# A change to a kernel

A Trainium2 kernel in raw Bass. Each change is traced through the code before it is run; then its result is given, and at the end why.

## The inputs

The reference program's inputs, by name, type and shape:

~~~text
x: float32 [10000, 512]
src: int32 [10000]
dst: int32 [10000]
L0_gnn_w: float32 [512, 1024]
L0_ffn_Wr: float32 [512, 8]
L0_ffn_br: float32 [8]
L0_ffn_W1: float32 [8, 512, 64]
L0_ffn_b1: float32 [8, 64]
L0_ffn_W2: float32 [8, 64, 512]
L0_ffn_b2: float32 [8, 512]
~~~

## The kernel

This version passes the check below. Parts that the changes do not touch are left out, as marked.

~~~python
from contextlib import ExitStack
import concourse.bass as bass
from concourse import mybir
from concourse.bass import OrderedEngineSet
F32 = mybir.dt.float32
F32R = mybir.dt.float32r
F16 = mybir.dt.float16
I32 = mybir.dt.int32
ALU = mybir.AluOpType
ACT = mybir.ActivationFunctionType
AX = mybir.AxisListType
P = 128
ITEMS = 2
TRIP = ITEMS * P
UNROLL = 4
EPS = 1e-5
MSG_SCALE = 2048.0
TIE = 1e-38
NORM_STEPS = 2
EDGE_STEPS = 10
NORM2_STEPS = 6
ROUTE_STEPS = 10
def tile_of(k, c):
    return UNROLL * k + c
def uses(k, c, slots):
    return UNROLL // slots * k + c // slots
def moe_gnn_kernel(nc, x, edges, dst, w_gnn, w_router, b_router, w1, b1, w2, b2, out):
    N, D = x.shape
    E = dst.shape[0]
    KC = D // P
    X = b_router.shape[0]
    F = w1.shape[1] // X
    H = X * F
    TILES = -(-N // P)
    TAIL = N - (TILES - 1) * P
    EC = -(-E // P)
    EP = E // EC
    ER = E - EP * EC
    ALL_ITEMS = -(-E // P)
    E_PAD = E + TRIP
    SP_ = 99
    SC = (E - 1) // SP_
    assert SP_ * SC == E - 1 and D == 4 * P and H == D and X == 8
    assert P == 1 << 7
    edge_list = nc.dram_tensor("edge_list", (E_PAD, 2), I32, kind="Internal").ap()
    deg_rows = nc.dram_tensor("deg_rows", (TILES, P + 1), F32, kind="Internal").ap()
    ctx = ExitStack()
    with ctx:
        def sb(name, shape, dt=F32):
            return ctx.enter_context(nc.sbuf_tensor(name, shape, dt))
        def pb(name, dt=F32):
            return ctx.enter_context(nc.psum_tensor(name, [P, 512], dt))
        def sem(name):
            return ctx.enter_context(nc.semaphore(name))
# ... lines 55 to 57 left out
        wg_lo = sb("wg_lo", [P, 2 * KC, D], F32R)
        w1_hi = sb("w1_hi", [P, KC, H], F32R)
        w1_lo = sb("w1_lo", [P, KC, H], F32R)
        w2_hi = sb("w2_hi", [P, KC, D], F32R)
        w2_lo = sb("w2_lo", [P, KC, D], F32R)
# ... lines 63 to 94 left out
        before = sb("before", [TILES, 2 * TILES])
# ... lines 96 to 106 left out
        plan = sb("plan", [1, 2, TILES], I32)
# ... lines 108 to 131 left out
        xn2 = sb("xn2", [P, D])
        x2t_hi = sb("x2t_hi", [P, KC, P], F32R)
        x2t_lo = sb("x2t_lo", [P, KC, P], F32R)
        lgt = sb("lgt", [2 * X, P])
        lg = sb("lg", [P, X])
# ... lines 137 to 161 left out
        z_ps = [pb("z0_ps"), pb("z1_ps")]
        h_ps = pb("h_ps")
        y_ps = pb("y_ps")
        t2_ps = pb("t2_ps")
# ... lines 166 to 175 left out
        s_pre = sem("vector_setup")
# ... lines 177 to 208 left out
        s_x2t = sem("x2_transposed")
        s_x2hi = sem("x2t_hi_ready")
        s_x2lo = sem("x2t_lo_ready")
        s_lgt = sem("logits_done")
        s_lgc = sem("logits_copied")
        s_lg = sem("logits_transposed")
        s_rt = sem("route_steps")
        s_exp = sem("exp_ready")
        s_gt = sem("gate_transposed")
        s_gtc = sem("gate_rows_ready")
        s_h = sem("hidden_done")
        s_hg = sem("hidden_gated")
        s_ht = sem("hidden_transposed")
# ... lines 222 to 227 left out
        def f32(ap):
            return ap.bitcast(F32)
        def at_least(eng, s, value):
            if not isinstance(value, int) or value > 0:
                eng.wait_ge(s, value)
        def wait_apart(eng, *waits):
            for s, n in waits:
                at_least(eng, s, n)
            eng.sem_inc(s_apart, 1)
        def periods(eng, period):
            first, last = 3, 3 + (TILES - 4 - 3) // UNROLL * UNROLL
            for u in range(-3, first):
                period(0, u)
            with nc.Fori(0, (last - first) // UNROLL, engines=OrderedEngineSet([eng.engine]), hint_back_edge=True) as k:
                for i in range(UNROLL):
                    period(k, first + i)
            for u in range(last, TILES + 1):
                period(0, u)
        def known(k, c):
            looped = not isinstance(k, int)
            return [looped or 0 <= c + i < TILES for i in (-1, 0, 1, 2, 3)]
        def items_to(eng, further, v):
            return 0 if isinstance(v, int) and v == 0 else eng.snap(further) + v
        def buffer_free(n, a, first):
            return n if first else n - 1
        def more_items(eng, v, items, count, second, further, pairs, two_items):
            with eng.If(items > 1):
                second(1 if count == 0 else eng.snap(further) + (v + 1))
                eng.reg_add(further, further, 1)
                with eng.If(items > 2):
                    with eng.Fori(2, items, 2) as j:
                        two_items(j, eng.snap(further) + (v + 1), None if pairs is None else eng.snap(pairs))
                        eng.reg_add(further, further, 2)
                        if pairs is not None:
                            eng.reg_add(pairs, pairs, 1)
        def rows_of(k, c):
            return P if not isinstance(k, int) or c < TILES - 1 else TAIL
        @block.sync
        def _(sync):
            sync.wait_ge(s_const, 1)
            sync.dma_start(dst_all[0:EP, :], dst[0:EP * EC].rearrange("(p c) -> p c", c=EC)).then_inc(s_dst, 16)
            sync.dma_start(dst_a[:, :], dst[0:E - 1].rearrange("(p c) -> p c", c=SC)).then_inc(s_pairs, 16)
            sync.dma_start(dst_b[:, :], dst[1:E].rearrange("(p c) -> p c", c=SC)).then_inc(s_pairs, 16)
            sync.dma_start(edge_list[0:E, :].rearrange("(q r) c -> q (r c)", q=16),
                           edges.rearrange("(q r) c -> q (r c)", q=16)).then_inc(s_list, 16)
            sync.wait_ge(s_const, 3)
            sync.dma_start(edge_list[E:E_PAD, :].rearrange("(p r) c -> p r c", p=P),
                           pad_rows[:, :, :]).then_inc(s_list, 16)
            wg_v = w_gnn.rearrange("(c p) n -> p c n", p=P)
            sync.dma_start(w_stage[:, 0:KC, :], wg_v[:, 0:KC, :]).then_inc(s_wg[0], 16)
            def load_x(k, c):
                n = rows_of(k, c)
                sync.dma_start(x_in[0:n, c % 4, :], x[bass.ds(tile_of(k, c) * P, n), :]).then_inc(s_x[c % 4], 16)
            def load_edges(k, c):
                t, slot = tile_of(k, c), c % 2
                at_least(sync, s_raw[slot][1], 16 * uses(k, c, 2))
                start = sync.value_load(plan[0:1, 0, bass.ds(t, 1)], min_val=0, max_val=E)
                sync.dma_start(edge[:, slot, :, :],
                               edge_list[bass.ds(start, TRIP), :].rearrange("(a p) c -> p a c", a=ITEMS)
                               ).then_inc(s_edge[slot], 16)
                sync.dma_start(rdeg[:, slot, :], deg_rows[bass.ds(t, 1), :].broadcast_to((P, P + 1))
                               ).then_inc(s_rdeg[slot], 16)
            for t in range(4):
                load_x(0, t)
            sync.dma_start(w_stage[:, KC:2 * KC, :], wg_v[:, KC:2 * KC, :]).then_inc(s_wg[1], 16)
            sync.wait_ge(s_wlo, KC)
            sync.dma_start(w_stage[:, 0:KC, :], w1.rearrange("(c p) n -> p c n", p=P)).then_inc(s_w1, 16)
            sync.wait_ge(s_wlo, 2 * KC)
            sync.dma_start(w_stage[:, KC:2 * KC, :], w2.rearrange("(c p) n -> p c n", p=P)).then_inc(s_w2, 16)
            sync.wait_ge(s_pre, 24)
            sync.dma_start(deg_rows[:, :], deg_tab[:, :]).then_inc(s_deg, 16)
            sync.wait_ge(s_deg, 16)
            sync.wait_ge(s_list, 32)
            def period(k, c):
                prev, cur, nx1, nx2, nx3 = known(k, c)
                u = tile_of(k, c)
                if nx3:
                    if prev:
                        sync.wait_ge(s_lgt, u)
                    elif nx1:
                        sync.wait_ge(s_mtlo, u + 2)
                    load_edges(k, c + 3)
                    if prev:
                        load_x(k, c + 3)
                if prev:
                    n = rows_of(k, c - 1)
                    sync.wait_ge(s_out, u)
                    sync.dma_start(out[bass.ds((u - 1) * P, n), :], o_sb[0:n, (c - 1) % 2, :]).then_inc(s_st[(c - 1) % 2], 16)
            periods(sync, period)
            sync.wait_ge(s_st[0], 16 * ((TILES + 1) // 2))
            sync.wait_ge(s_st[1], 16 * (TILES // 2))
        @block.gpsimd
        def _(pool):
# ... lines 321 to 347 left out
            chunks = [(wg_lo, wg_hi, c, c) for c in range(2 * KC)]
            chunks += [(w1_lo, w1_hi, c, c) for c in range(KC)] + [(w2_lo, w2_hi, c, KC + c) for c in range(KC)]
            for n, (lo, hi, c, at) in enumerate(chunks):
                pool.wait_ge(s_whi, n + 1)
                pool.tensor_tensor(lo[:, c, :], w_stage[:, at, :], f32(hi[:, c, :]), op=ALU.subtract).then_inc(s_wlo, 1)
            def gather(slot, edges_there):
                wait_apart(pool, (s_edge[slot], edges_there))
                for a in range(ITEMS):
                    pool.indirect_dma_start(
                        out=raw[:, slot, a, :], out_offset=None, in_=x[:, :],
                        in_offset=bass.IndirectOffsetOnAxis(ap=edge[:, slot, a, 0:1], axis=0),
                        bounds_check=N - 1, oob_is_err=False).then_inc(s_raw[slot][a], 16)
            further = pool.alloc_register("pool_further")
            pairs = pool.alloc_register("pool_pairs")
            pool.reg_mov(further, 0)
            pool.reg_mov(pairs, 0)
            def message_lo(n, a, first):
                pool.wait_ge(s_msg, n + 1)
                pool.wait_ge(s_mhi, n + 1)
                at_least(pool, s_sum, buffer_free(n, a, first))
                pool.tensor_tensor(msg_lo[:, a, :], msg[:, a, :], msg_hi[:, a, :], op=ALU.subtract).then_inc(s_mlo, 1)
            pool.wait_ge(s_pre, 24)
            def period(k, c):
                prev, cur, nx1, nx2, nx3 = known(k, c)
                if nx3:
                    gather((c + 3) % 2, 16 * (uses(k, c + 3, 2) + 1))
                if nx2:
                    v = tile_of(k, c + 2)
                    items = pool.value_load(plan[0:1, 1, bass.ds(v, 1)], min_val=1, max_val=ALL_ITEMS)
                    message_lo(items_to(pool, further, v), 0, True)
                    def two_items(j, n, turns):
                        start = pool.value_load(plan[0:1, 0, bass.ds(v, 1)], min_val=0, max_val=E)
                        row = pool.snap(nc.s_assert_within(start + j * P, min_val=0, max_val=E,
                                                           skip_runtime_bounds_check_because="a turn starts before the last edge"))
                        wait_apart(pool, (s_sum, n))
                        pool.dma_start(edge[:, 2, :, :],
                                       edge_list[bass.ds(row, TRIP), :].rearrange("(a p) c -> p a c", a=ITEMS)
                                       ).then_inc(s_edge[2], 16)
                        gather(2, (turns + 1) * 16)
                        for a in range(ITEMS):
                            message_lo(n + a, a, False)
                    more_items(pool, v, items, c + 2, lambda n: message_lo(n, 1, False), further, pairs, two_items)
            periods(pool, period)
        @block.scalar
        def _(act):
            act.wait_ge(s_const, 1)
            act.dma_start(dst_all[EP:EP + 1, 0:ER], dst[EP * EC:E].rearrange("(p c) -> p c", p=1)).then_inc(s_dst, 16)
            act.dma_start(wr_stage[:, :, :], w_router.rearrange("(c p) n -> p c n", p=P)).then_inc(s_small, 16)
            act.wait_ge(s_const, 8)
            act.dma_start(br16[0:X, :], b_router.rearrange("(p c) -> p c", c=1)).then_inc(s_small, 16)
            for i in range(3):
                act.dma_start(b2_stage[i * X:(i + 1) * X, :], b2[:, :]).then_inc(s_small, 16)
            for i in range(2):
                act.dma_start(b1_stage[i:i + 1, :], b1.rearrange("(p c) -> p c", p=1)).then_inc(s_small, 16)
            chunks = [(wg_hi, c, c, s_wg[c // KC]) for c in range(2 * KC)]
            chunks += [(w1_hi, c, c, s_w1) for c in range(KC)] + [(w2_hi, c, KC + c, s_w2) for c in range(KC)]
            for hi, c, at, s in chunks:
                act.wait_ge(s, 16)
                act.activation(hi[:, c, :], w_stage[:, at, :], ACT.Copy).then_inc(s_whi, 1)
            further = act.alloc_register("act_further")
            act.reg_mov(further, 0)
            def edge_rows(n, slot, a, first, tile=None):
                lanes = slice(1, 2) if tile is None else slice(0, 2)
                if tile is not None:
                    act.wait_ge(s_norm, NORM_STEPS * (tile[0] + 1))
                act.wait_ge(s_es, n * EDGE_STEPS + 4)
                act.activation(ln_v[:, lanes], mv[:, lanes, 1], ACT.Ln, bias=eps_col[:, 0:1]).then_inc(s_ln, 1)
                act.wait_ge(s_ln, n + 1)
                act.activation(guess[:, lanes], ln_v[:, lanes], ACT.Exp, scale=-0.5).then_inc(s_guess, 1)
                yield
                act.wait_ge(s_es, n * EDGE_STEPS + 10)
                if tile is not None:
                    at_least(act, s_xt, tile[0])
                    act.activation(xn[:, :], x_in[:, tile[1], :], ACT.Identity, bias=shift[:, 0:1],
                                   scale=scale[:, 0:1]).then_inc(s_xn, 1)
                yield
                at_least(act, s_mlo, buffer_free(n, a, first))
                act.activation(msg[:, a, :], raw[:, slot, a, :], ACT.Identity, bias=shift[:, 1:2],
                               scale=scale[:, 1:2]).then_inc(s_msg, 1)
                at_least(act, s_sum, buffer_free(n, a, first))
                act.activation(msg_hi[:, a, :], raw[:, slot, a, :], ACT.Identity, bias=shift[:, 1:2],
                               scale=scale[:, 1:2]).then_inc(s_mhi, 1)
                yield
            def item(n, slot, a):
                for _ in edge_rows(n, slot, a, False):
                    pass
            def two_items(j, n, turns):
                for a in range(ITEMS):
                    item(n + a, 2, a)
            def period(k, c):
                prev, cur, nx1, nx2, nx3 = known(k, c)
                u = tile_of(k, c)
                if nx2:
                    v = u + 2
                    items = act.value_load(plan[0:1, 1, bass.ds(v, 1)], min_val=1, max_val=ALL_ITEMS)
                if nx2:
                    rows = edge_rows(items_to(act, further, v), c % 2, 0, True, (v, (c + 2) % 4))
                    next(rows)
                    next(rows)
                if prev:
                    act.wait_ge(s_ht, u)
                    at_least(act, s_y, u - 1)
                    act.activation(ht_hi[:, :, :], t13_ps[:, :].rearrange("p (c n) -> p c n", c=KC), ACT.Copy).then_inc(s_hthi, 1)
                    act.wait_ge(s_gt, u)
                    act.activation(gt_rows[:, :], r_ps[0:3 * X, 256:256 + P], ACT.Copy).then_inc(s_gtc, 1)
                if cur:
                    act.wait_ge(s_n2, NORM2_STEPS * u + 2)
                    act.activation(ln_v2[:, :], mv2[:, 1:2], ACT.Ln, bias=eps_col[:, 0:1]).then_inc(s_ln2, 1)
                    act.wait_ge(s_ln2, u + 1)
                    act.activation(guess2[:, :], ln_v2[:, :], ACT.Exp, scale=-0.5).then_inc(s_guess2, 1)
                if nx2:
                    next(rows)
                if cur:
                    act.wait_ge(s_n2, NORM2_STEPS * u + 6)
                    at_least(act, s_x2t, u)
                    act.activation(xn2[:, :], x1[:, c % 2, :], ACT.Identity, bias=shift2[:, 0:1],
                                   scale=rstd2[:, 0:1]).then_inc(s_xn2, 1)
                if nx2:
                    more_items(act, v, items, c + 2, lambda n: item(n, c % 2, 1), further, None, two_items)
                if cur:
                    act.wait_ge(s_x2t, u + 1)
                    at_least(act, s_h, u)
                    act.activation(x2t_hi[:, :, :], t2_ps[:, :].rearrange("p (c n) -> p c n", c=KC), ACT.Copy).then_inc(s_x2hi, 1)
                if nx2:
                    act.wait_ge(s_xt, v + 1)
                    act.activation(xt_hi[:, :, :], t13_ps[:, :].rearrange("p (c n) -> p c n", c=KC), ACT.Copy).then_inc(s_xthi, 1)
                if cur:
                    act.wait_ge(s_lgt, u + 1)
                    act.activation(lgt[:, :], r_ps[0:2 * X, 0:P], ACT.Identity, bias=br16[:, 0:1]).then_inc(s_lgc, 1)
                if nx2:
                    act.wait_ge(s_sum, act.snap(further) + (v + 1))
                    at_least(act, s_z, u + 1)
                    act.activation(mt_hi[:, c % 2, :, :], m_ps[:, :].rearrange("p (c n) -> p c n", c=KC), ACT.Copy,
                                   scale=1.0 / MSG_SCALE).then_inc(s_mthi, 1)
                if cur:
                    act.wait_ge(s_rt, ROUTE_STEPS * u + 2)
                    act.activation(ex[:, :], lg[:, :], ACT.Exp, bias=neg_max[:, 0:1],
                                   accum_out=ex_sum[:, 0:1]).then_inc(s_exp, 1)
            act.wait_ge(s_small, 16 * 7)
            act.preload_act_table_set("natural_log_exp_and_others")
            act.wait_ge(s_pre, 24)
            periods(act, period)
        @block.tensor
        def _(pe):
            pe.wait_ge(s_pre, 7)
            for c in range(EC):
                last = nc.tensor.matmul(r_ps[0:TILES, 0:P], in_tile[:, c, :], in_node[:, c, :],
                                        start=(c == 0), stop=(c == EC - 1))
            last.then_inc(s_hist, 1)
            pe.wait_ge(s_const, 11)
            pe.wait_ge(s_pre, 12)
            nc.tensor.matmul(m_ps[0:1, 0:2 * TILES], count[:, :], before[:, :], start=True, stop=True).then_inc(s_span, 1)
            nc.tensor.matmul(m_ps[0:1, 256:257], fall[:, :], ones[0:SP_, 0:1], start=True, stop=True).then_inc(s_span, 1)
            further = pe.alloc_register("pe_further")
            pe.reg_mov(further, 0)
            def product(bank, hi, lo, w_hi, w_lo, w_from, start, stop):
                for c in range(KC):
                    nc.tensor.matmul(bank[:, :], hi[:, c, :], w_hi[:, w_from + c, :], start=start and c == 0, stop=False)
                    nc.tensor.matmul(bank[:, :], hi[:, c, :], w_lo[:, w_from + c, :], start=False, stop=False)
                    last = nc.tensor.matmul(bank[:, :], lo[:, c, :], w_hi[:, w_from + c, :], start=False,
                                            stop=stop and c == KC - 1)
                return last
            def sum_item(n, a, first):
                pe.wait_ge(s_mlo, n + 1)
                for c in range(KC):
                    for part in (msg_hi, msg_lo):
                        last = nc.tensor.matmul(m_ps[:, c * P:(c + 1) * P], part[:, a, c * P:(c + 1) * P],
                                                onehot[:, a, :], start=first and c == 0 and part is msg_hi,
                                                stop=False, skip_group_check=True)
                last.then_inc(s_sum, 1)
            def two_items(j, n, turns):
                for a in range(ITEMS):
                    sum_item(n + a, a, False)
            def transpose_rows(bank, rows):
                for c in range(KC):
                    last = nc.tensor.transpose(bank[:, c * P:(c + 1) * P], rows[:, c * P:(c + 1) * P], ident[:, :])
                return last
            def period(k, c):
                prev, cur, nx1, nx2, nx3 = known(k, c)
                u = tile_of(k, c)
                v = u + 2
                if nx2:
                    items = pe.value_load(plan[0:1, 1, bass.ds(v, 1)], min_val=1, max_val=ALL_ITEMS)
                if cur:
                    if isinstance(k, int) and c == 0:
                        pe.wait_ge(s_wlo, 2 * KC)
                    pe.wait_ge(s_mtlo, u + 1)
                    product(z_ps[c % 2], mt_hi[:, c % 2, :, :], mt_lo[:, c % 2, :, :], wg_hi, wg_lo, KC, False, True).then_inc(s_z, 1)
                if prev:
                    pe.wait_ge(s_hg, u)
                    transpose_rows(t13_ps, hid[:, :, :].rearrange("p x f -> p (x f)")).then_inc(s_ht, 1)
                    pe.wait_ge(s_rt, ROUTE_STEPS * u)
                    nc.tensor.transpose(r_ps[0:3 * X, 256:256 + P], gate_parts[:, :, :].rearrange("p a x -> p (a x)"),
                                        ident[:, :]).then_inc(s_gt, 1)
                if nx1:
                    if isinstance(k, int) and c == -1:
                        pe.wait_ge(s_wlo, KC)
                    pe.wait_ge(s_xtlo, u + 2)
                    at_least(pe, s_x1, u)
                    product(z_ps[(c + 1) % 2], xt_hi, xt_lo, wg_hi, wg_lo, 0, True, False).then_inc(s_zx, 1)
                if prev:
                    if isinstance(k, int) and c == 1:
                        pe.wait_ge(s_wlo, 4 * KC)
                    pe.wait_ge(s_htlo, u)
                    at_least(pe, s_out, u - 1)
                    pe.wait_ge(s_gtc, u)
                    nc.tensor.matmul(y_ps[:, :], gt_rows[:, :], b2_rows[:, :], start=True, stop=False)
                    product(y_ps, ht_hi, ht_lo, w2_hi, w2_lo, 0, False, True).then_inc(s_y, 1)
                if cur:
                    pe.wait_ge(s_xn2, u + 1)
                    at_least(pe, s_x2lo, u)
                    transpose_rows(t2_ps, xn2[:, :]).then_inc(s_x2t, 1)
                if nx2:
                    pe.wait_ge(s_xn, v + 1)
                    at_least(pe, s_htlo, u)
                    at_least(pe, s_xtlo, v)
                    transpose_rows(t13_ps, xn[:, :]).then_inc(s_xt, 1)
                    at_least(pe, s_mtlo, v)
                    sum_item(items_to(pe, further, v), 0, True)
                    more_items(pe, v, items, c + 2, lambda n: sum_item(n, 1, False), further, None, two_items)
                if cur:
                    if isinstance(k, int) and c == 0:
                        pe.wait_ge(s_wlo, 3 * KC)
                        pe.wait_ge(s_pre, 35)
                    at_least(pe, s_gtc, u)
                    for part, ready in ((x2t_hi, s_x2hi), (x2t_lo, s_x2lo)):
                        pe.wait_ge(ready, u + 1)
                        for c_ in range(KC):
                            last = nc.tensor.matmul(r_ps[0:2 * X, 0:P], wr[:, c_, :], part[:, c_, :],
                                                    start=(part is x2t_hi and c_ == 0), stop=(part is x2t_lo and c_ == KC - 1))
                    last.then_inc(s_lgt, 1)
                    at_least(pe, s_hg, u)
                    nc.tensor.matmul(h_ps[:, :], ones2[:, :], b1_rows[:, :], start=True, stop=False)
                    for c_ in range(KC):
                        if c_ == KC - 1:
                            pe.wait_ge(s_lgc, u + 1)
                        nc.tensor.matmul(h_ps[:, :], x2t_hi[:, c_, :], w1_hi[:, c_, :], start=False, stop=False)
                    nc.tensor.transpose(r_ps[:, 128:128 + 2 * X], lgt[:, :], ident[0:2 * X, 0:2 * X]).then_inc(s_lg, 1)
                    for c_ in range(KC):
                        nc.tensor.matmul(h_ps[:, :], x2t_hi[:, c_, :], w1_lo[:, c_, :], start=False, stop=False)
                        last = nc.tensor.matmul(h_ps[:, :], x2t_lo[:, c_, :], w1_hi[:, c_, :], start=False, stop=(c_ == KC - 1))
                    last.then_inc(s_h, 1)
            pe.wait_ge(s_pre, 24)
            periods(pe, period)
        @block.vector
        def _(dve):
            def upto(n):
                dve.wait_ge(s_pre, n)
            dve.wait_ge(s_const, 17)
            dve.wait_ge(s_dst, 32)
            dve.tensor_scalar(hi_i[:, :], dst_all[:, :], 7, None, op0=ALU.arith_shift_right).then_inc(s_pre, 1)
            dve.tensor_scalar(lo_i[:, :], dst_all[:, :], P - 1, None, op0=ALU.bitwise_and).then_inc(s_pre, 1)
            dve.tensor_copy(iota16[:, :], iota_i[:, :]).then_inc(s_pre, 1)
            upto(1)
            dve.tensor_copy(dst_tile[:, :], hi_i[:, :]).then_inc(s_pre, 1)
            upto(2)
            dve.tensor_copy(dst_node[:, :], lo_i[:, :]).then_inc(s_pre, 1)
            upto(5)
            dve.tensor_tensor(in_tile[:, :, :], dst_tile[:, :].unsqueeze(2).broadcast_to((P, EC, TILES)),
                              iota16[:, 0:TILES].unsqueeze(1).broadcast_to((P, EC, TILES)), op=ALU.is_equal).then_inc(s_pre, 1)
            dve.tensor_tensor(in_node[:, :, :], dst_node[:, :].unsqueeze(2).broadcast_to((P, EC, P)),
                              iota16[:, :].unsqueeze(1).broadcast_to((P, EC, P)), op=ALU.is_equal).then_inc(s_pre, 1)
            dve.tensor_copy(iota[:, :], iota_i[:, :]).then_inc(s_pre, 1)
            dve.tensor_copy(deg_tab[:, P:P + 1], base_i[:, :]).then_inc(s_pre, 1)
            dve.wait_ge(s_pairs, 32)
            dve.tensor_tensor(falls[:, :], dst_a[:, :], dst_b[:, :], op=ALU.is_gt).then_inc(s_pre, 1)
            upto(10)
            dve.tensor_reduce(fall[:, :], falls[:, :], axis=AX.X, op=ALU.add).then_inc(s_pre, 1)
            dve.wait_ge(s_hist, 1)
            dve.tensor_reduce(count[:, :], r_ps[0:TILES, 0:P], axis=AX.X, op=ALU.add).then_inc(s_pre, 1)
            dve.tensor_scalar(degree[:, :], r_ps[0:TILES, 0:P], 1.0, None, op0=ALU.max).then_inc(s_pre, 1)
            upto(13)
            dve.reciprocal(deg_tab[:, 0:P], degree[:, :]).then_inc(s_pre, 1)
            dve.wait_ge(s_span, 2)
            dve.tensor_copy(span[:, :, :], m_ps[0:1, 0:2 * TILES].rearrange("p (a t) -> p a t", a=2)).then_inc(s_pre, 1)
            dve.tensor_scalar(unsorted[:, :], m_ps[0:1, 256:257], 1.0, None, op0=ALU.min).then_inc(s_pre, 1)
            upto(16)
            dve.tensor_scalar(is_sorted[:, :], unsorted[:, :], -1.0, 1.0, op0=ALU.mult, op1=ALU.add).then_inc(s_pre, 1)
            dve.tensor_scalar(items_i[:, :], span[:, 1, :], float(P - 1), None, op0=ALU.add).then_inc(s_pre, 1)
            upto(18)
            dve.tensor_scalar(items_s[:, :], items_i[:, :], 7, None, op0=ALU.arith_shift_right).then_inc(s_pre, 1)
            upto(19)
            dve.tensor_scalar(items_f[:, :], items_s[:, :], 1.0, None, op0=ALU.max).then_inc(s_pre, 1)
            upto(20)
            dve.tensor_scalar(more[:, :], items_f[:, :], -1.0, float(ALL_ITEMS), op0=ALU.mult, op1=ALU.add).then_inc(s_pre, 1)
            upto(21)
            dve.scalar_tensor_tensor(more[:, :], more[:, :], unsorted[:, 0:1], items_f[:, :],
                                     op0=ALU.mult, op1=ALU.add).then_inc(s_pre, 1)
            dve.tensor_scalar(plan[:, 0, :], span[:, 0, :], is_sorted[:, 0:1], None, op0=ALU.mult).then_inc(s_pre, 1)
            upto(22)
            dve.tensor_copy(plan[:, 1, :], more[:, :]).then_inc(s_pre, 1)
            dve.wait_ge(s_small, 16 * 7)
            dve.tensor_copy(b2_hi[:, :].bitcast(F32R), b2_stage[:, :]).then_inc(s_pre, 1)
            dve.tensor_copy(b1_hi[:, :].bitcast(F32R), b1_stage[:, :]).then_inc(s_pre, 1)
            dve.tensor_copy(wr[:, :, 0:X], wr_stage[:, :, :]).then_inc(s_pre, 1)
            upto(27)
            dve.tensor_tensor(b2_lo[:, :], b2_stage[:, :], b2_hi[:, :], op=ALU.subtract).then_inc(s_pre, 1)
            dve.tensor_tensor(b1_lo[:, :], b1_stage[:, :], b1_hi[:, :], op=ALU.subtract).then_inc(s_pre, 1)
            dve.tensor_tensor(wr[:, :, X:2 * X], wr_stage[:, :, :], f32(wr[:, :, 0:X]), op=ALU.subtract).then_inc(s_pre, 1)
            dve.tensor_scalar(b2_hi[:, :], b2_hi[:, :], is_hi[:, 0:1], None, op0=ALU.mult).then_inc(s_pre, 1)
            dve.tensor_scalar(b1_hi[:, :], b1_hi[:, :], is_hi[0:2, 1:2], None, op0=ALU.mult).then_inc(s_pre, 1)
            upto(32)
            dve.scalar_tensor_tensor(b2_rows[:, :], b2_lo[:, :], is_lo[:, 0:1], b2_hi[:, :], op0=ALU.mult, op1=ALU.add).then_inc(s_pre, 1)
            dve.scalar_tensor_tensor(b1_rows[:, :], b1_lo[:, :], is_lo[0:2, 1:2], b1_hi[:, :], op0=ALU.mult, op1=ALU.add).then_inc(s_pre, 1)
            dve.tensor_copy(ones2[:, :], ones[0:2, :]).then_inc(s_pre, 1)
            dve.memset(weight[:, 0:1], 1.0 / MSG_SCALE).then_inc(s_pre, 1)
            upto(36)
            further = dve.alloc_register("dve_further")
            pairs = dve.alloc_register("dve_pairs")
            dve.reg_mov(further, 0)
            dve.reg_mov(pairs, 0)
            def edge_stats(n, slot, rd, a, loads):
                dve.wait_ge(s_edge[slot], loads)
                dve.tensor_scalar(rel[:, :], edge[:, slot, a, 1:2], rdeg[:, rd, P:P + 1], None,
                                  op0=ALU.subtract).then_inc(s_es, 1)
                dve.wait_ge(s_raw[slot][a], loads)
                dve.bn_stats(stat_e[:, :], raw[:, slot, a, :]).then_inc(s_es, 1)
            def edge_part(n, slot, rd, a, first, lanes, settle):
                base = n * EDGE_STEPS
                def step(i):
                    dve.wait_ge(s_es, base + i)
                step(1)
                at_least(dve, s_sum, buffer_free(n, a, first))
                dve.tensor_scalar(onehot[:, a, :], iota[:, :], rel[:, 0:1], None, op0=ALU.is_equal).then_inc(s_es, 1)
                wait_apart(dve, (s_es, base + 2))
                dve.bn_aggr(mv[:, 1, :], stat_e[:, :]).then_inc(s_es, 1)
                step(3)
                dve.scalar_tensor_tensor(weighted[:, :], onehot[:, a, :], 1.0, rdeg[:, rd, 0:P], op0=ALU.mult,
                                         op1=ALU.mult, accum_out=weight[:, 1:2]).then_inc(s_es, 1)
                settle()
                dve.wait_ge(s_guess, n + 1)
                dve.scalar_tensor_tensor(newton[:, lanes], guess[:, lanes], -0.5, guess[:, lanes],
                                         op0=ALU.mult, op1=ALU.mult).then_inc(s_es, 1)
                step(6)
                dve.scalar_tensor_tensor(newton[:, lanes], mv[:, lanes, 1], EPS, newton[:, lanes],
                                         op0=ALU.add, op1=ALU.mult).then_inc(s_es, 1)
                step(7)
                dve.scalar_tensor_tensor(rstd[:, lanes], newton[:, lanes], 1.5, guess[:, lanes],
                                         op0=ALU.add, op1=ALU.mult).then_inc(s_es, 1)
                step(8)
                at_least(dve, s_mhi, n)
                dve.scalar_tensor_tensor(scale[:, lanes], rstd[:, lanes], MSG_SCALE, weight[:, lanes],
                                         op0=ALU.mult, op1=ALU.mult).then_inc(s_es, 1)
                step(9)
                dve.scalar_tensor_tensor(shift[:, lanes], mv[:, lanes, 0], -1.0, scale[:, lanes],
                                         op0=ALU.mult, op1=ALU.mult).then_inc(s_es, 1)
            def period(k, c):
                prev, cur, nx1, nx2, nx3 = known(k, c)
                u = tile_of(k, c)
                v = u + 2
                def norm2(n):
                    if not cur:
                        return
                    base = NORM2_STEPS * u
                    if n == 0:
                        dve.wait_ge(s_z, u + 1)
                        dve.scalar_tensor_tensor(x1[:, c % 2, :], z_ps[c % 2][:, :], 0.0, x_in[:, c % 4, :],
                                                 op0=ALU.max, op1=ALU.add).then_inc(s_x1, 1)
                    elif n == 1:
                        dve.wait_ge(s_x1, u + 1)
                        dve.bn_stats(stat2[:, :], x1[:, c % 2, :]).then_inc(s_n2, 1)
                    elif n == 2:
                        wait_apart(dve, (s_n2, base + 1))
                        dve.bn_aggr(mv2[:, :], stat2[:, :]).then_inc(s_n2, 1)
                    elif n == 3:
                        dve.wait_ge(s_n2, base + 2)
                        dve.wait_ge(s_guess2, u + 1)
                        dve.scalar_tensor_tensor(newton2[:, :], guess2[:, :], -0.5, guess2[:, :],
                                                 op0=ALU.mult, op1=ALU.mult).then_inc(s_n2, 1)
                    elif n == 4:
                        dve.wait_ge(s_n2, base + 3)
                        dve.scalar_tensor_tensor(newton2[:, :], mv2[:, 1:2], EPS, newton2[:, :],
                                                 op0=ALU.add, op1=ALU.mult).then_inc(s_n2, 1)
                    elif n == 5:
                        dve.wait_ge(s_n2, base + 4)
                        at_least(dve, s_xn2, u)
                        dve.scalar_tensor_tensor(rstd2[:, :], newton2[:, :], 1.5, guess2[:, :],
                                                 op0=ALU.add, op1=ALU.mult).then_inc(s_n2, 1)
                    elif n == 6:
                        dve.wait_ge(s_n2, base + 5)
                        dve.scalar_tensor_tensor(shift2[:, :], mv2[:, 0:1], -1.0, rstd2[:, :],
                                                 op0=ALU.mult, op1=ALU.mult).then_inc(s_n2, 1)
                def hidden_lo():
                    if prev:
                        dve.wait_ge(s_hthi, u)
                        at_least(dve, s_y, u - 1)
                        dve.tensor_tensor(ht_lo[:, :, :], t13_ps[:, :].rearrange("p (c n) -> p c n", c=KC),
                                          f32(ht_hi[:, :, :]), op=ALU.subtract).then_inc(s_htlo, 1)
                if prev:
                    dve.wait_ge(s_h, u)
                    at_least(dve, s_ht, u - 1)
                    dve.scalar_tensor_tensor(hid[:, :, :], h_ps[:, :].rearrange("p (x f) -> p x f", x=X), 0.0,
                                             gate[:, :].unsqueeze(2).broadcast_to((P, X, F)),
                                             op0=ALU.max, op1=ALU.mult).then_inc(s_hg, 1)
                if nx2:
                    items = dve.value_load(plan[0:1, 1, bass.ds(v, 1)], min_val=1, max_val=ALL_ITEMS)
                    n = items_to(dve, further, v)
                    def settle():
                        dve.wait_ge(s_norm, NORM_STEPS * v + 2)
                    wait_apart(dve, (s_norm, NORM_STEPS * v + 1))
                    dve.bn_aggr(mv[:, 0, :], stat[:, :]).then_inc(s_norm, 1)
                    edge_part(n, c % 2, c % 2, 0, True, slice(0, 2), settle)
                for i in range(3):
                    norm2(i)
                hidden_lo()
                for i in range(3, 7):
                    norm2(i)
                if nx2:
                    def item(n, slot, a, loads):
                        edge_stats(n, slot, c % 2, a, loads)
                        edge_part(n, slot, c % 2, a, False, slice(1, 2), lambda: None)
                    def two_items(j, n, turns):
                        for a in range(ITEMS):
                            item(n + a, 2, a, (turns + 1) * 16)
                    more_items(dve, v, items, c + 2, lambda n: item(n, c % 2, 1, 16 * (uses(k, c + 2, 2) + 1)),
                               further, pairs, two_items)
                if nx3:
                    w = v + 1
                    n = items_to(dve, further, w)
                    dve.wait_ge(s_rdeg[(c + 3) % 2], 16 * (uses(k, c + 3, 2) + 1))
                    edge_stats(n, (c + 3) % 2, (c + 3) % 2, 0, 16 * (uses(k, c + 3, 2) + 1))
                    dve.wait_ge(s_x[(c + 3) % 4], 16 * (uses(k, c + 3, 4) + 1))
                    dve.bn_stats(stat[:, :], x_in[:, (c + 3) % 4, :]).then_inc(s_norm, 1)
                if prev:
                    dve.wait_ge(s_y, u)
                    at_least(dve, s_st[(c - 1) % 2], 16 * uses(k, c - 1, 2))
                    dve.tensor_tensor(o_sb[:, (c - 1) % 2, :], y_ps[:, :], x1[:, (c - 1) % 2, :],
                                      op=ALU.add).then_inc(s_out, 1)
                if cur:
                    dve.wait_ge(s_x2hi, u + 1)
                    at_least(dve, s_h, u)
                    dve.tensor_tensor(x2t_lo[:, :, :], t2_ps[:, :].rearrange("p (c n) -> p c n", c=KC),
                                      f32(x2t_hi[:, :, :]), op=ALU.subtract).then_inc(s_x2lo, 1)
                if nx2:
                    dve.wait_ge(s_xthi, v + 1)
                    dve.tensor_tensor(xt_lo[:, :, :], t13_ps[:, :].rearrange("p (c n) -> p c n", c=KC),
                                      f32(xt_hi[:, :, :]), op=ALU.subtract).then_inc(s_xtlo, 1)
                if cur:
                    def routed(n):
                        dve.wait_ge(s_rt, ROUTE_STEPS * u + n)
                    dve.wait_ge(s_lg, u + 1)
                    at_least(dve, s_gt, u)
                    dve.tensor_reduce(lg[:, :], r_ps[:, 128:128 + 2 * X].rearrange("p (a x) -> p x a", a=2),
                                      axis=AX.X, op=ALU.add).then_inc(s_rt, 1)
                    routed(1)
                    dve.tensor_reduce(neg_max[:, :], lg[:, :], axis=AX.X, op=ALU.max, negate=True).then_inc(s_rt, 1)
                    dve.tensor_tensor(lg_diff[:, :, :], lg[:, :].unsqueeze(1).broadcast_to((P, X, X)),
                                      lg[:, :].unsqueeze(2).broadcast_to((P, X, X)), op=ALU.subtract).then_inc(s_rt, 1)
                    routed(3)
                    dve.tensor_tensor(beats[:, :, :], lg_diff[:, :, :], tie_bar[:, :, :], op=ALU.is_ge).then_inc(s_rt, 1)
                    routed(4)
                    dve.tensor_reduce(rank[:, :], beats[:, :, :], axis=AX.X, op=ALU.add).then_inc(s_rt, 1)
                if nx2:
                    dve.wait_ge(s_mthi, v + 1)
                    at_least(dve, s_z, u + 1)
                    dve.scalar_tensor_tensor(mt_lo[:, c % 2, :, :], m_ps[:, :].rearrange("p (c n) -> p c n", c=KC),
                                             1.0 / MSG_SCALE, f32(mt_hi[:, c % 2, :, :]), op0=ALU.mult,
                                             op1=ALU.subtract).then_inc(s_mtlo, 1)
                if cur:
                    dve.wait_ge(s_exp, u + 1)
                    dve.reciprocal(r_sum[:, :], ex_sum[:, :]).then_inc(s_rt, 1)
                    routed(5)
                    dve.scalar_tensor_tensor(ex_top[:, :], rank[:, :], 1.5, ex[:, :], op0=ALU.is_lt, op1=ALU.mult).then_inc(s_rt, 1)
                    routed(7)
                    dve.tensor_scalar(gate[:, :], ex_top[:, :], r_sum[:, 0:1], None, op0=ALU.mult).then_inc(s_rt, 1)
                    dve.tensor_scalar(gate_parts[:, 0:2, :].bitcast(F32R), ex_top[:, :].unsqueeze(1).broadcast_to((P, 2, X)),
                                      r_sum[:, 0:1], None, op0=ALU.mult).then_inc(s_rt, 1)
                    routed(9)
                    dve.tensor_tensor(gate_parts[:, 2, :], gate[:, :], gate_parts[:, 0, :], op=ALU.subtract).then_inc(s_rt, 1)
            periods(dve, period)
    return nc
_OUT = ((10000, 512), "float32")
def kernel(x, src, dst, L0_gnn_w, L0_ffn_Wr, L0_ffn_br, L0_ffn_W1, L0_ffn_b1, L0_ffn_W2, L0_ffn_b2):
    import numpy as np
    import concourse.bacc as bacc
# ... lines 823 to 825 left out
    X, D, F = w1.shape
# ... lines 827 to 837 left out
    }
    nc = bacc.Bacc("TRN2", target_bir_lowering=False, num_devices=1)
    feed, args = {}, []
    for name, a in arrays.items():
        a = np.ascontiguousarray(a)
        feed[f"in_{name}"] = a
        args.append(nc.dram_tensor(f"in_{name}", a.shape, mybir.dt.from_np(a.dtype), kind="ExternalInput").ap())
    shape, dtype = _OUT
    args.append(nc.dram_tensor("out_0", shape, mybir.dt.from_np(np.dtype(dtype)), kind="ExternalOutput").ap())
    moe_gnn_kernel(nc, *args)
    r = run_bass_kernel_spmd(nc, [feed], core_ids=[0])
    return r.results[0]["out_0"]
~~~

## The check

Each version is built for the chip and then run in the instruction-level simulator with its race detector on. The run must end, and the outputs must be finite and agree with the reference within bounds. A version can fail by a data race, a semaphore race, a deadlock, NaN or inf, wrong values, a read of memory that it has not written, or a refusal by the build. The simulator fills memory that was never written with NaN and refuses most reads of bytes that still belong to an earlier tile. The race detector takes semaphore waits and drains, with what follows from them, as order. Queue order serves between TensorE's matmuls and transposes, except in the row-tile case below; on another engine it does not order a compute instruction's write after an earlier compute instruction's read, whatever the distance. It also counts as data races, when nothing orders them, two engines on one PSUM bank and 32-partition quadrant, reads included; two matmuls from different row tiles of one tiling mode into one bank and quadrant; and two Pool instructions in which different Q7 cores both read or both write the same 16 partitions, the cores being counted from each operand's start partition. A wait on an engine's compute instruction covers its earlier compute instructions. Most reads of SBUF or PSUM bytes last written under another tensor's name are refused, padding included.

## Change 1, to the kernel above

~~~diff
--- before.py
+++ after.py
@@ -424,6 +424,7 @@
                 at_least(act, s_mlo, buffer_free(n, a, first))
                 act.activation(msg[:, a, :], raw[:, slot, a, :], ACT.Identity, bias=shift[:, 1:2],
                                scale=scale[:, 1:2]).then_inc(s_msg, 1)
+                yield
                 at_least(act, s_sum, buffer_free(n, a, first))
                 act.activation(msg_hi[:, a, :], raw[:, slot, a, :], ACT.Identity, bias=shift[:, 1:2],
                                scale=scale[:, 1:2]).then_inc(s_mhi, 1)
@@ -443,13 +444,15 @@
                 if nx2:
                     rows = edge_rows(items_to(act, further, v), c % 2, 0, True, (v, (c + 2) % 4))
                     next(rows)
-                    next(rows)
                 if prev:
                     act.wait_ge(s_ht, u)
                     at_least(act, s_y, u - 1)
                     act.activation(ht_hi[:, :, :], t13_ps[:, :].rearrange("p (c n) -> p c n", c=KC), ACT.Copy).then_inc(s_hthi, 1)
                     act.wait_ge(s_gt, u)
                     act.activation(gt_rows[:, :], r_ps[0:3 * X, 256:256 + P], ACT.Copy).then_inc(s_gtc, 1)
+                if nx2:
+                    next(rows)
+                    next(rows)
                 if cur:
                     act.wait_ge(s_n2, NORM2_STEPS * u + 2)
                     act.activation(ln_v2[:, :], mv2[:, 1:2], ACT.Ln, bias=eps_col[:, 0:1]).then_inc(s_ln2, 1)
@@ -569,25 +572,30 @@
                     if isinstance(k, int) and c == 0:
                         pe.wait_ge(s_wlo, 3 * KC)
                         pe.wait_ge(s_pre, 35)
-                    at_least(pe, s_gtc, u)
-                    for part, ready in ((x2t_hi, s_x2hi), (x2t_lo, s_x2lo)):
-                        pe.wait_ge(ready, u + 1)
+                    def route(part, start):
                         for c_ in range(KC):
                             last = nc.tensor.matmul(r_ps[0:2 * X, 0:P], wr[:, c_, :], part[:, c_, :],
-                                                    start=(part is x2t_hi and c_ == 0), stop=(part is x2t_lo and c_ == KC - 1))
-                    last.then_inc(s_lgt, 1)
+                                                    start=start and c_ == 0, stop=not start and c_ == KC - 1)
+                        return last
+                    def hidden(part, weights, c_from, c_to):
+                        for c_ in range(c_from, c_to):
+                            last = nc.tensor.matmul(h_ps[:, :], part[:, c_, :], weights[:, c_, :], start=False,
+                                                    stop=part is x2t_lo and c_ == KC - 1)
+                        return last
+                    pe.wait_ge(s_x2hi, u + 1)
+                    at_least(pe, s_gtc, u)
+                    route(x2t_hi, True)
                     at_least(pe, s_hg, u)
                     nc.tensor.matmul(h_ps[:, :], ones2[:, :], b1_rows[:, :], start=True, stop=False)
-                    for c_ in range(KC):
-                        if c_ == KC - 1:
-                            pe.wait_ge(s_lgc, u + 1)
-                        nc.tensor.matmul(h_ps[:, :], x2t_hi[:, c_, :], w1_hi[:, c_, :], start=False, stop=False)
+                    hidden(x2t_hi, w1_hi, 0, 2)
+                    pe.wait_ge(s_x2lo, u + 1)
+                    route(x2t_lo, False).then_inc(s_lgt, 1)
+                    hidden(x2t_hi, w1_hi, 2, KC)
+                    pe.wait_ge(s_lgc, u + 1)
+                    hidden(x2t_hi, w1_lo, 0, 1)
                     nc.tensor.transpose(r_ps[:, 128:128 + 2 * X], lgt[:, :], ident[0:2 * X, 0:2 * X]).then_inc(s_lg, 1)
-                    for c_ in range(KC):
-                        nc.tensor.matmul(h_ps[:, :], x2t_hi[:, c_, :], w1_lo[:, c_, :], start=False, stop=False)
-                        last = nc.tensor.matmul(h_ps[:, :], x2t_lo[:, c_, :], w1_hi[:, c_, :], start=False, stop=(c_ == KC - 1))
-                    last.then_inc(s_h, 1)
-            pe.wait_ge(s_pre, 24)
+                    hidden(x2t_hi, w1_lo, 1, KC)
+                    hidden(x2t_lo, w1_hi, 0, KC).then_inc(s_h, 1)
             periods(pe, period)
         @block.vector
         def _(dve):
@@ -747,10 +755,9 @@
                     wait_apart(dve, (s_norm, NORM_STEPS * v + 1))
                     dve.bn_aggr(mv[:, 0, :], stat[:, :]).then_inc(s_norm, 1)
                     edge_part(n, c % 2, c % 2, 0, True, slice(0, 2), settle)
-                for i in range(3):
-                    norm2(i)
+                norm2(0)
                 hidden_lo()
-                for i in range(3, 7):
+                for i in range(1, 7):
                     norm2(i)
                 if nx2:
                     def item(n, slot, a, loads):
~~~

### Trace

1. The diff, in order.
   - `edge_rows` (ScalarE): a `yield` is added between `msg` and `msg_hi`.
   - ScalarE `period`: the second `next(rows)` moves below the `prev` block, and a third is added. Touches `xn`, `msg`, `ht_hi`, `gt_rows`, `s_xn`, `s_msg`, `s_hthi`, `s_gtc`.
   - TensorE `cur` block: helpers `route` and `hidden`; the hidden matmuls interleave with the router matmuls. Touches `r_ps`, `h_ps`, `s_x2hi`, `s_x2lo`, `s_lgt`, `s_lgc`, `s_lg`, `s_h`.
   - TensorE, before `periods(pe, period)`: `pe.wait_ge(s_pre, 24)` is removed.
   - VectorE `period`: `hidden_lo()` moves from after `norm2(2)` to after `norm2(0)`.

2. Generator count. The segments are now: Ln/Exp; `xn`; `msg`; `msg_hi`, the last ending on the old `yield`. The period calls `next` once, then twice, then once: four segments for four calls, so no StopIteration and nothing unissued. `item` exhausts the generator with its `for` loop, so further items still issue everything in order.

3. Does moving `xn` behind the `ht_hi` read make a cycle? ScalarE now waits on `s_ht >= u` first. TensorE raises it after `s_hg >= u`, which VectorE raises at the top of its period after `s_h >= u`, from the previous TensorE period. Before that transpose TensorE waits for `s_mtlo >= u+1`, also from the previous period on VectorE. VectorE's `s_guess` wait needs only the first segment, which ScalarE still issues before `s_ht`. TensorE's `xn` transpose stands later in its period, after `s_htlo >= u`. At u=1: `s_hg`=1, `s_ht`=1, `ht_hi`, then `xn` for tile 3, all reachable. `s_gt >= u` needs `s_rt >= 10u`, whose steps end VectorE's previous period. No cycle here.

4. Does `msg` before the Ln of `ln_v2` stall anything? `msg` waits `s_es >= 10n+10`, finished by `edge_part` before `norm2(0)`, and `s_mlo >= n-1` for the first item, raised by Pool for the preceding item. Its reads of `shift` and `scale` still follow step 10. Pool's `message_lo` waits for both `s_msg` and `s_mhi`, so the wider gap between them only delays it. `scale` is overwritten only after `s_mhi >= n`, and `msg_hi` follows `msg` on ScalarE, so that guard still covers both readers.

5. VectorE's move. `hidden_lo` needs `s_hthi >= u`, which ScalarE now reaches before `xn`, and the earlier `s_y >= u-1`. `norm2(1)` and `norm2(2)` keep `s_x1 >= u+1` and `s_n2 >= 6u+1`. ScalarE's `ln_v2` waits on `6u+2`, behind `hidden_lo`; `ht_hi` stands ahead of it on ScalarE, so the order is consistent.

6. TensorE interleaving. `route(x2t_hi, True)` starts the group in `r_ps` quadrant 0; the `hidden` matmuls go to `h_ps`, another bank; `route(x2t_lo, False)` then accumulates. No other `r_ps` write with `start` falls between, so the bits are kept, as the Trainium skill's PSUM page describes for a group whose later matmuls lack `first_mm`. The `lgt` transpose into columns 128 to 143 comes after `s_lgc >= u+1`, hence after ScalarE's read of that bank. `s_gtc >= u` still precedes the first router matmul, and `s_hg >= u` still precedes the starting matmul in `h_ps`. The loops cover w1_hi chunks 0..1 and 2..3, w1_lo chunk 0 and 1..3, and x2t_lo with w1_hi 0..3: 12 products, as before. `stop` is true only on the final product.

7. What did the removed wait order? TensorE's remaining setup waits are `s_pre >= 7`, `s_const >= 11` and `s_pre >= 12`. Period u=-3 has only `nx3`, and TensorE issues nothing. Period u=-2 has v=0 and `nx2`, so its first instruction is `items = pe.value_load(plan[0:1, 1, bass.ds(v, 1)], min_val=1, max_val=ALL_ITEMS)`. The 24th increment of `s_pre` is attached to `dve.tensor_copy(plan[:, 1, :], more[:, :])`, the sole printed writer of these bytes. Does any other wait stand between?

8. It does not. The TensorE queue runs the two `m_ps` matmuls with `s_span`, `reg_mov`, then the load. `s_wlo`, `s_xtlo` and `s_mlo` waits all come later: at u=-2 `sum_item` waits `s_mlo >= 1`, which implies Pool's `s_pre >= 24`, but only after the load. That later wait does protect `m_ps` from being overwritten before VectorE's `span` read; it cannot protect `plan`.

9. Timing of the first load. VectorE needs `s_span >= 2`, so the span matmuls must complete, then a dependent chain: `span`, `items_i`, `items_s` at `upto(18)`, `items_f`, `more` twice, and the copy at `upto(22)`. The load needs none of it. Dispatch of the span matmuls is enough, since the PSUM page says the sequencer only waits for earlier instructions to be dispatched. So the load comes while `plan` row 1 is still unwritten and holds the NaN fill; as int32 that is no count in [1, `ALL_ITEMS`]. The same pair, load and later VectorE write, is also unordered, a data race.

10. Ranking. The structural moves close. The missing wait leaves TensorE's first `value_load` of `plan` ahead of its producer. The read comes first in time and meets unwritten memory; the race exists too, but its second access, the VectorE write, comes later. The forecast is a read of never-written memory, or the bound on the loaded value tripping, with a data-race report as the close alternative.

Verdict before the run: it reads memory that it has not written, or goes out of bounds (chance of passing: 3 in 100).

### Result

The version read memory that it had not written, or went out of bounds.

~~~text
RuntimeError: Attempt to read data for sbuf tensor plan (id: 58) accessed memory that's uninitialized
~~~

## Trying a fix

Steps 7 to 9 found this fault: the uninitialized read of `plan` (id: 58) is TensorE's first `value_load`, left without `pe.wait_ge(s_pre, 24)`. A repair must order that load after the 24th increment of `s_pre`; restoring the wait before `periods(pe, period)` covers every later load too.

~~~diff
--- before.py
+++ after.py
@@ -597,4 +597,5 @@
                     hidden(x2t_hi, w1_lo, 1, KC)
                     hidden(x2t_lo, w1_hi, 0, KC).then_inc(s_h, 1)
+            pe.wait_ge(s_pre, 24)
             periods(pe, period)
         @block.vector
~~~

The 24th increment follows the copy into `plan` row 1, so TensorE's load reads finished bytes, and the other engines that load `plan` and compute are behind the same count. VectorE reaches 24 without needing anything from TensorE beyond `s_hist` and `s_span`, so the wait cannot deadlock. The remaining risk is a second fault in the moved ScalarE segments, the interleaved router matmuls or the moved `hidden_lo()`, which the early stop would have hidden; the traced waits appear to close there. Chance of passing: 85 in 100.

The patched version passed the check.

The run confirms that ordering TensorE's loads after `plan` is complete is enough, and that the moves pass this check together; no moved hunk was run alone, and the patched version was not run on a chip. The patch cures the fault. It gives up only TensorE's early passage from setup into its periods. The same wait could stand after `pe.reg_mov(further, 0)`, also ahead of the first load.

## Why change 1 failed

The deciding rule comes from the code and from the Trainium skill's overview: engines run in parallel and synchronize only through semaphores. Before the change, the deleted wait alone held TensorE's first load of `plan` behind VectorE's copy; SP, Pool and ScalarE kept waits of their own. A run on a chip could go wrong too, since the load could take stale bytes as the item count; that was not run.

The trace in hindsight. Steps 7 to 9 decided it. Step 2, recounted: `edge_rows` has four yields and the period makes four `next` calls, so it stands. Step 6's count of 12 products and step 7's thresholds also stand. Two details are false, and neither changes the verdict. Step 3 says that `s_mtlo >= u+1` comes from VectorE's previous period; period u raises `s_mtlo` to u+3, so that value comes from two periods before, and the wait is met even earlier. Step 4 says that `msg` waits `s_mlo >= n-1` for the first item; `buffer_free` returns n when `first` is true, so it waits `s_mlo >= n`, which Pool raises for the preceding item. The result settles the doubt left in step 10: the uninitialized read is reported, not the race on the same pair. That race is the same fault, and the patched version does not have it. The pass also shows that the moves of steps 2 to 6 are accepted by this check. No step rested on left-out lines, except that the writer of `plan` was the sole printed one.

To carry over. When a rewritten block ends next to an engine's setup wait, check that the wait survives, and for each deleted wait find that engine's first read of what it covered, here a register load ahead of every later data wait.
